# A change to a kernel

A Trainium2 kernel in raw Bass. Each change is traced through the code before it is run; then its result is given, and at the end why.

## The inputs

From the reference program:

~~~python
kernel_name = 'mk_sandwich_d2_jaxref_r8_7b5e5b'
~~~

The reference program's inputs, by name, type and shape:

~~~text
L0_attn_x: float32 [8, 256, 128]
L0_attn_w_qkv: float32 [384, 128]
L0_attn_w_out: float32 [128, 128]
L0_attn_b_out: float32 [128]
L0_attn_norm_g: float32 [1, 16, 1, 1]
L0_attn_norm_b: float32 [1, 16, 1, 1]
L0_ffn_Wqkv: float32 [6, 128, 3072]
L0_ffn_q_scale: float32 [6, 64]
L0_ffn_k_scale: float32 [6, 64]
L0_ffn_Wo: float32 [6, 1024, 128]
L0_ffn_ln_g: float32 [6, 128]
L0_ffn_ln_b: float32 [6, 128]
L0_ffn_W1: float32 [6, 128, 682]
L0_ffn_b1: float32 [6, 682]
L0_ffn_W2: float32 [6, 341, 128]
L0_ffn_b2: float32 [6, 128]
L1_attn_Wq: float32 [128, 128]
L1_attn_Wk: float32 [128, 128]
L1_attn_Wv: float32 [128, 128]
L1_attn_Wo: float32 [128, 128]
L1_attn_rel_emb: float32 [32, 16]
L1_ffn_gate_w: float32 [128, 8]
L1_ffn_gate_b: float32 [8]
L1_ffn_w1: float32 [8, 128, 512]
L1_ffn_b1: float32 [8, 512]
L1_ffn_w2: float32 [8, 512, 128]
L1_ffn_b2: float32 [8, 128]
~~~

## The kernel

This version passes the check below. Parts that the changes do not touch are left out, as marked.

~~~python
from contextlib import ExitStack
import concourse.bass as bass
from concourse import mybir
from concourse.alu_op_type import AluOpType as ALU
ACT = mybir.ActivationFunctionType
F32 = mybir.dt.float32
BF16 = mybir.dt.bfloat16
AX = mybir.AxisListType.X
P = 128
B, S, DIM, H = 8, 256, 128, 16
TOK = B * S
DEPTH = 6
ITEMS = DEPTH * B
DH = 64
PAIRS = H // 2
WIN = 32
# ... lines 17 to 22 left out
KW = WIN + S
WIDTHS = [("ident", P), ("onesm", P), ("blk", P), ("headm", 4), ("onehot", 384), ("neg", 384), ("ones", WIN),
          ("mhalf", H), ("rot", 4 * 2 * DH), ("rope", 4 * S), ("lower", NE * NE), ("upper", NE * NE)]
# ... lines 26 to 28 left out
    COL[_name] = (NCONST, NCONST + _width)
    NCONST += _width
# ... lines 31 to 37 stand in the diff
ORDER1 = [(j, slot - APART1 * j) for slot in range(VISITS1 + APART1 * (GROUPS1 - 1)) for j in range(GROUPS1)
          if 0 <= slot - APART1 * j < VISITS1]
# ... lines 40 to 42 left out
JOBS = [job for y in range(4)
        for job in ((0, range(y, H, 4)), (1, range(y, H // 2, 4)), (1, range(H // 2 + y, H, 4)))]
# ... lines 45 to 47 left out
def wait(eng, s, value):
    if not isinstance(value, int) or value > 0:
        eng.wait_ge(s, value)
def build(nc, a, out):
    ctx = ExitStack()
    with ctx:
        def sb(name, shape, dt=F32):
            return ctx.enter_context(nc.sbuf_tensor(name, shape, dt))
        def sem(name):
            return ctx.enter_context(nc.semaphore(name))
        bank = [ctx.enter_context(nc.psum_tensor(f"bank{i}", [P, 512], F32)) for i in range(3)]
# ... lines 59 to 61 left out
        lnbank = ctx.enter_context(nc.psum_tensor("lnbank", [P, 512], F32))
# ... lines 63 to 65 left out
        def const(name):
            return cst[:, COL[name][0]:COL[name][1]]
        ident, onesm, blk = const("ident"), const("onesm"), const("blk")
# ... lines 69 to 72 left out
        qk = sb("qk", [P, 16, 512])
        work = qk[:, 8:16, :].rearrange("p (k a) n -> p k a n", k=4)
        xin = work[:, 0:2].rearrange("p k a (i m) -> p (k a i) m", m=DIM)
        lnd = sb("lnd", [P, 512])
        lnsq = sb("lnsq", [P, 512])
        lnt = sb("lnt", [P, 512])
        lnv = sb("lnv", [P, 4])
        lnr = sb("lnr", [P, 4])
# ... lines 81 to 93 left out
        xf = sb("xf", [P, S])
# ... lines 95 to 104 left out
        mx = sb("mx", [P, 3, PAIRS])
# ... lines 106 to 110 left out
        qTf = qT[:, :, :].rearrange("p a t -> p (a t)")
# ... lines 112 to 122 left out
        px = sb("px", [P, 2, 512])
# ... lines 124 to 145 left out
        s3wo = wv[:, 0:P]
        s3xn = t1[:, 0, 0:S]
        s3part = qn
        dn, rdn = (sb(n, [P, 2, 2 * H]) for n in ("dn", "rdn"))
        rdw = sb("rdw", [P, 2, 2 * P])
        s3q, s3k = t1[:, 1, 0:S], (t1[:, 1, S:2 * S], t1[:, 0, S:2 * S])
        qm = rotf[:, 0:8 * S].rearrange("p (o y t) -> p o y t", o=2, y=4)
# ... lines 153 to 180 left out
        yn = px[:, 0, :]
        outs = px[:, 1, :]
        ld_tables = sem("ld_tables")
        ld_const, ld_x, ld_s1, ld_vec = sem("ld_const"), sem("ld_x"), sem("ld_s1"), sem("ld_vec")
# ... lines 185 to 197 stand in the diff
        xs_ready = sem("xs_ready")
        p_full, v_full, t_full = sem("p_full"), sem("v_full"), sem("t_full")
        v_even = [sem("v_even0"), sem("v_even1")]
        v_done, t_done = sem("v_done"), sem("t_done")
        sq_done, n2_raw, n2_done, rn_done = sem("sq_done"), sem("n2_raw"), sem("n2_done"), sem("rn_done")
        parts_done, sum_done, rot_done = sem("parts_done"), sem("sum_done"), sem("rot_done")
        sc_full, po_full, hd_full, ct_full = sem("sc_full"), sem("po_full"), sem("hd_full"), sem("ct_full")
        mx_done, sh_done, px_done = sem("mx_done"), sem("sh_done"), sem("px_done")
        seeded = sem("seeded")
        pt_full, pt_done = sem("pt_full"), sem("pt_done")
        ot_full, ot_done = sem("ot_full"), sem("ot_done")
# ... lines 209 to 215 stand in the diff
                                          "ysq", "t", "rs", "out")}
        s1bank = bank + [obank[:, 0, :], obank[:, 1, :], lnbank]
        upbank = (bank[2], bank[3], obank[:, 1, :])
# ... lines 219 to 222 left out
        def _(sp):
# ... lines 224 to 228 left out
            for col, name in enumerate(("L0_attn_norm_g", "L0_attn_norm_b")):
                per_head = a[name].rearrange("o h c d -> h (o c d)")
                sp.dma_start(nrm[:, col:col + 1], bass.AP(per_head.tensor, 0, [[1, H], [0, HD], [1, 1]])).then_inc(ld_s1, 16)
# ... lines 232 to 240 left out
            def load_v(l):
                sp.dma_start(wv[:, :], a["L0_ffn_Wqkv"][l, :, 2 * H * DH:3 * H * DH]).then_inc(ld_v, 16)
# ... lines 243 to 267 left out
            sp.dma_start(gw[:, :], a["L1_ffn_gate_w"]).then_inc(ld_gate, 16)
            sp.dma_start(gb[:, :], a["L1_ffn_gate_b"].partition_broadcast(P)).then_inc(ld_gate, 16)
            sp.dma_start(mb1[:, :, :], a["L1_ffn_b1"].rearrange("e (c p) -> p e c", p=P), allow_slow_non_contiguous=True).then_inc(ld_gate, 16)
            sp.dma_start(mb2[:, :, :].rearrange("p e n -> p (e n)"),
                         a["L1_ffn_b2"].rearrange("e n -> (e n)").partition_broadcast(P)).then_inc(ld_gate, 16)
            def load_xs(t, b, odd):
                if t < B:
                    sp.wait_ge(ln_done, unit1(b // 2, 2) + 1)
# ... lines 276 to 278 left out
                sp.dma_start(xs[0:64, odd, WIN:KW], Z[0:64, b, :]).then_inc(xs_ready, 16)
                sp.dma_start(xs[64:P, odd, WIN + 1:KW], Z[64:P, b, 0:S - 1]).then_inc(xs_ready, 16)
# ... lines 281 to 286 left out
            def layer(l, first, last):
                for n in range(B):
                    t = l * B + n
                    sp.wait_ge(v_done, 4 * t + 1)
# ... lines 291 to 298 left out
                    sp.wait_ge(v_done, 4 * t + 2)
                    spread_values(t, 1, 0)
                    wait(sp, o_full, 4 * t)
# ... lines 302 to 311 left out
                    sp.wait_ge(v_done, 4 * t + 3)
# ... lines 313 to 320 left out
                    sp.wait_ge(v_done, 4 * t + 4)
# ... lines 322 to 324 left out
            sp.dma_start(bias[:, :, :], bass.AP(relu_dram.ap().tensor, 0, [[1, P], [384, H], [1, S]])).then_inc(rel_in, 16)
            for l in range(1, DEPTH - 1):
                layer(l, False, False)
            layer(DEPTH - 1, False, True)
            sp.wait_ge(p_full, 8 * ITEMS)
# ... lines 330 to 336 stand in the diff
            for e in range(NE):
                sp.dma_start(mw2[e // 4][:, e % 4], a["L1_ffn_w2"][e].rearrange("(c p) n -> p c n", p=P)).then_inc(ld_s4, 16)
            outv = out.rearrange("(g b) (i p) m -> g p (b i) m", b=2, p=P)
            for g in range(0, B // 2):
                sp.wait_ge(s4["out"], g + 1)
                sp.dma_start(outv[g], outs.rearrange("p (i m) -> p i m", i=4)).then_inc(stored, 16)
# ... lines 343 to 361 stand in the diff
                mm = nc.tensor.transpose(bank[1][:, c * P:c * P + P], w1raw[:, c, :], ident)
            mm.then_inc(s1["wt"], 1)
            nc.tensor.matmul(bank[2][0:H, 0:384], relv[:, :], const("onehot")[0:WIN, :], start=True, stop=True).then_inc(s3["u"], 1)
# ... lines 365 to 367 left out
            def mean1(src, b):
                nc.tensor.matmul(b[:, :], onesm, src, start=True, stop=True).then_inc(ln_mean, 1)
# ... lines 370 to 379 left out
            def visit1(j, k):
# ... lines 381 to 392 left out
                if k == 4:
                    pe.wait_ge(ln_done, unit1(j, 0) + 1)
# ... lines 395 to 462 left out
            def turn(i, c, s, last=False):
                pe.wait_ge(rot_done, 4 * i + c // 2 + 1)
# ... lines 465 to 470 left out
                mm.then_inc(t_full, 1)
            def values(i, w, odd):
                if w == 0:
                    pe.wait_ge(ld_v, (i // B) * 16 + 16)
                wait(pe, v_done, 4 * i + w)
# ... lines 476 to 480 left out
            def scores(i, k):
# ... lines 482 to 494 left out
                mm.then_inc(sc_full, 1)
# ... lines 496 to 501 left out
            def weigh(i, k):
# ... lines 503 to 515 left out
                mm.then_inc(o_full, 1)
# ... lines 517 to 541 left out
            def contract(i):
                pe.wait_ge(h_done, 3 * i + 3)
                pe.wait_ge(ld_w2, (i // B) * 32 + 32)
                for c in range(3):
                    mm = nc.tensor.matmul(bank[2][:, 0:S], w2[:, c, :], hT[:, c, :], start=(c == 0), stop=(c == 2))
                mm.then_inc(ct_full, 1)
            def step(t, odd, p0, p1, p2, p3=True):
                i, f = t - 1, t - 2
                for s in range(8):
                    if p0:
                        projection(t, s, odd)
                    if s >= LAG and p0:
                        turn(t, s - LAG, s)
# ... lines 555 to 561 stand in the diff
                        scores(i, s // 2 + 1)
                    if s == 6 and p0:
                        scores(t, 0)
                    if s in (2, 4, 6) and p1:
                        turn_out(i, s // 2 - 1)
                    if s == 0 and p2:
                        turn_out(f, 3)
                    if s % 2 == 0 and p1:
                        turn_probs(i, s // 2)
                    if s % 2 == 1 and p1:
                        weigh(i, s // 2)
                    if s in (3, 5, 7) and p0:
                        values(t, s // 2 - 1, odd)
                    if s == 1 and p1:
                        values(i, 3, 1 - odd)
                    if s == 0 and p2:
# ... lines 578 to 592 stand in the diff
            nc.tensor.matmul(bank[4][:, :], ident_bf, maskv[:, 0, :], start=True, stop=True).then_inc(seeded, 1)
            step(0, 0, True, False, False, False)
            step(1, 1, True, True, False, False)
            step(2, 0, True, True, True, False)
            step(3, 1, True, True, True)
# ... lines 598 to 609 stand in the diff
                                              start=True, stop=True)
                else:
                    for n in range(2):
                        mm = nc.tensor.matmul(lnbank[:, n * P:n * P + P], s3xn[:, n * P:n * P + P], s3w[:, 4 * P:5 * P],
                                              start=True, stop=True)
                mm.then_inc(s3["proj"], 1)
            def out3(b):
                pe.wait_ge(s3["ot"], b + 1)
                nc.tensor.matmul(lnbank[:, S:2 * S], s3wo, s3ot, start=True, stop=True).then_inc(s3["y"], 1)
# ... lines 619 to 624 stand in the diff
                    ln_var_pe(S, u + slot // 4)
                if slot in (2, 5):
                    ln_wide_pe(S, u + slot // 5)
                if slot == 3:
# ... lines 629 to 638 stand in the diff
                    wait(pe, s3["v"], min(b + 3, B))
                    ln_mean_pe(s3y, S, u)
                if slot == 10:
                    ln_var_pe(S, u)
                if slot == 11:
                    ln_wide_pe(S, u)
            def scores3(b, odd, y):
                if y == 0:
                    pe.wait_ge(s3["qk"], 2 * b + 2)
                    pe.wait_ge(s3["qm"], b + 1)
                wait(pe, s3["mx"], NJ * b + 3 * y)
# ... lines 650 to 655 left out
                mm.then_inc(s3["full"], 1)
            def turn3(n):
                pe.wait_ge(s3["px"], n + 1)
# ... lines 659 to 681 left out
            def spread_inverses(b):
                pe.wait_ge(s3["rdb"], b + 1)
                pe.wait_ge(s3["raw"], b + 1)
# ... lines 685 to 687 left out
            def step3(b, odd, next_batch, batch_before):
                u = 3 * b + (LN_S3 + 1)
                for m in range(NJ if next_batch else NJ + 4):
# ... lines 691 to 699 left out
                    if next_batch:
                        prepare(b + 1, m, u if batch_before else LN_S3 + 2)
                    if batch_before:
                        finish(b - 1, m, u + 2 if next_batch else u)
                    if m == 3 and batch_before:
# ... lines 705 to 714 stand in the diff
                step3(b, 1, True, True)
                step3(b + 1, 0, True, True)
            step3(B - 1, 1, False, True)
            for slot in range(8, 12):
                finish(B - 1, slot, LN_S4 - 1)
            pe.wait_ge(ld_gate, 64)
            pe.wait_ge(ld_s4, 16 * (NE + 1))
# ... lines 722 to 735 left out
            def down(n):
# ... lines 737 to 739 left out
                ob = (bank[4][:, :], obank[:, 0, :])[n % 2]
                for i in range(4):
                    for c in range(4):
                        mm = nc.tensor.matmul(ob[:, i * P:i * P + P], h1[:, e % 2, c, i * P:i * P + P], mw2[e // 4][:, e % 4, c, :],
                                              start=(c == 0), stop=(c == 3))
                mm.then_inc(s4["of"], 1)
            def gate_in(g):
                pe.wait_ge(ln_done, g + (LN_S4 + 1))
                wait(pe, s4["d"], GATE_OPS * (g - 1) + 1)
                for i in range(4):
                    mm = nc.tensor.matmul(bank[0][:, NE * i:NE * i + NE], s4xn[g % 2][:, i * P:i * P + P], gw[:, :],
                                          start=True, stop=True)
                mm.then_inc(s4["gate"], 1)
                pe.wait_ge(s4["xc"], g + 1)
                wait(pe, s4["xts"], g)
                for i in range(4):
                    mm = nc.tensor.transpose(bank[1][:, i * P:i * P + P], s4x[:, i * P:i * P + P], ident)
# ... lines 757 to 760 left out
            for n in range(4 * NE + 1):
# ... lines 762 to 766 left out
                norm_input(n // NE + 1, n % NE)
                if n % NE == 5 and n // NE + 1 < B // 2:
# ... lines 769 to 777 stand in the diff
            act.wait_ge(ld_s1, 80)
            def square1(j, n):
                act.wait_ge(ln_d, unit1(j, n) + 1)
                nc.scalar.activation(s1d[j], s1c[j], ACT.Square).then_inc(ln_sq, 1)
# ... lines 782 to 809 left out
            def squares(t, s):
                act.wait_ge(p_full, 8 * t + s + 1)
                wait(act, n2_raw, 4 * t + s // 2 - 1)
                nc.scalar.activation(qk[:, square_of(s), :], bank[s % 2][:, :], ACT.Square).then_inc(sq_done, 1)
            def take_values(i, j):
                act.wait_ge(v_full, 4 * i + j + 1)
                if j < 3:
                    wait(act, o_full, 4 * i - 2 + j)
                nc.scalar.copy(vp[:, 2 * j + 1, :, 0:DH], vbank[:, :].rearrange("p (a d) -> p a d", d=DH)).then_inc(v_done, 1)
            def take_turned(i, c, s):
                r, half, kind = c // 4, (c // 2) % 2, c % 2
                act.wait_ge(t_full, 8 * i + c + 1)
                wait(act, sc_full, 4 * i + half - (3 if c in (0, 2) else 1))
                src = bank[(s + 1) % 2][:, :].rearrange("p (a n) -> p a n", a=4)
# ... lines 824 to 830 left out
            def exps(i, k):
                act.wait_ge(sh_done, 4 * i + k + 1)
                wait(act, pt_full, 4 * i + k - 1)
                nc.scalar.activation(px[:, k % 2, :], sh[:, k % 2, :], ACT.Exp).then_inc(px_done, 1)
            def take_probs(i, k):
                act.wait_ge(pt_full, 4 * i + k + 1)
                wait(act, o_full, 4 * i + k - 1)
# ... lines 838 to 845 left out
            def gelu(i, c):
                n = P if c < 2 else FFR
                act.wait_ge(hd_full, 3 * i + c + 1)
                nc.scalar.activation(ge[0:n, c, :], bank[2][0:n, S:2 * S], ACT.Gelu,
                                     bias=b1g[0:n, c, bass.ds(i // B, 1)]).then_inc(ge_done, 1)
            def step(t, odd, p0, p1, p2, p3=True):
                i, f = t - 1, t - 2
                for s in range(8):
# ... lines 854 to 860 stand in the diff
                        take_turned(t, s - LAG, s)
                    if s < LAG and p1:
                        take_turned(i, s + 8 - LAG, s)
                    if s == 7 and p0:
                        exps(t, 0)
                    if s in (5, 6) and p2:
                        gelu(f, s - 5)
                    if s == 1 and p2:
                        act.wait_ge(z1_done, f + 1)
                        nc.scalar.copy(xf[0:64, :], Z[0:64, f % B, :])
                        nc.scalar.copy(xf[64:P, 1:S], Z[64:P, f % B, 0:S - 1]).then_inc(xf_ready, 1)
                    if s in (4, 6) and p0:
                        take_values(t, s // 2 - 2)
                    if s in (0, 2) and p1:
                        take_values(i, s // 2 + 2)
                    if s in (2, 4, 6) and p1:
                        take_out(i, s // 2 - 1)
                    if s == 0 and p2:
                        take_out(f, 3)
                    if s % 2 == 0 and p1:
# ... lines 881 to 886 stand in the diff
            step(1, 1, True, True, False, False)
            step(2, 0, True, True, True, False)
            step(3, 1, True, True, True)
# ... lines 890 to 901 stand in the diff
                        .then_inc(s3["v"], 1)
            def finish(b, slot, u):
                if slot == 8:
                    act.wait_ge(s3["y"], b + 1)
                    nc.scalar.copy(s3y, lnbank[:, S:2 * S]).then_inc(s3["ys"], 1)
                if slot == 9:
                    ln_sq_act(S, u)
            def take_turned3(n):
                act.wait_ge(s3["ptf"], n + 1)
                wait(act, s3["pv"], n - 1)
                nc.scalar.copy(pT[:, n % 2, :], bank[2][:, :]).then_inc(s3["pts"], 1)
            def exps3(b, m):
# ... lines 914 to 916 left out
                act.wait_ge(s3["mx"], n + 1)
                wait(act, s3["ptf"], n - 2)
                if m == 0:
                    wait(act, s3["rdn"], b - 1)
# ... lines 921 to 924 left out
                last.then_inc(s3["px"], 1)
            def take_raw(b):
                act.wait_ge(s3["pv"], NJ * b + NJ)
                wait(act, s3["ot"], b)
                nc.scalar.copy(s3raw.rearrange("p (r t) -> p r t", r=2),
                               bank[b % 2][:, 0:S].rearrange("p (r t) -> p r t", r=2)[:, :, ::-1]).then_inc(s3["raw"], 1)
            def step3(b, odd, next_batch, batch_before):
                u = 3 * b + (LN_S3 + 1)
                for m in range(NJ if next_batch else NJ + 4):
# ... lines 934 to 938 left out
                    if next_batch:
                        prepare(b + 1, 1 - odd, m - 1, u if batch_before else LN_S3 + 2)
                    if m == 3 and batch_before:
                        take_raw(b - 1)
                    if m == 15:
# ... lines 944 to 952 stand in the diff
                step3(b + 1, 0, True, True)
            step3(B - 1, 1, False, True)
            for slot in range(8, 12):
                finish(B - 1, slot, LN_S4 - 1)
            act.wait_ge(ld_gate, 64)
# ... lines 958 to 961 left out
            def squares_out(g):
                act.wait_ge(s4["t"], TAIL_OPS * g + 3)
                nc.scalar.activation(ysq, yc, ACT.Square).then_inc(s4["ysq"], 1)
            def turned_tokens(g):
                act.wait_ge(s4["xt"], g + 1)
                wait(act, s4["out"], g - 1)
                nc.scalar.copy(s4xt[g % 2], bank[1][:, :]).then_inc(s4["xts"], 1)
# ... lines 969 to 974 left out
            for n in range(4 * NE * (B // 2)):
# ... lines 976 to 985 left out
                if c == 3 and g + 1 < B // 2:
                    if e == 2:
                        ln_sq_act(512, g + 1 + LN_S4)
# ... lines 989 to 992 left out
                        gate_exps(g + 1)
            squares_out(B // 2 - 1)
# ... lines 995 to 1010 stand in the diff
            nc.vector.memset(xf[:, :], 0.0)
            nc.vector.memset(kT[:, :, :], 0.0).then_inc(cleared, 1)
# ... lines 1013 to 1018 left out
            tt(uh[:, :], bank[2][0:H, 0:384], const("neg")[0:H, :], ALU.add).then_inc(s3["ub"], 1)
            def centre1(src, j, n, b):
                dve.wait_ge(ln_mean, unit1(j, n) + 1)
                tt(s1c[j], src, b[:, :], ALU.subtract).then_inc(ln_d, 1)
            def eps1(j, n, b):
                dve.wait_ge(ln_var, unit1(j, n) + 1)
                nc.vector.tensor_scalar(s1lnv[:, j, :], b[:, 0:8].rearrange("p (i o) -> p i o", o=2)[:, :, 0],
                                        1e-5, None, ALU.add).then_inc(ln_eps, 1)
            def out1(dst, j, n, b):
                dve.wait_ge(ln_wide, unit1(j, n) + 1)
                tt(dst, s1c[j], b[:, :], ALU.mult).then_inc(ln_done, 1)
            def visit1(j, k):
# ... lines 1031 to 1038 left out
                if k == 6:
                    dve.wait_ge(s1["g"], j + 1)
                    tt(s1bd[j], two[:, :].rearrange("p (c n) -> p c n", c=4), blk.unsqueeze(1).broadcast_to([P, 4, P]), ALU.mult)
                    nc.vector.tensor_scalar(s1bv[:, j, :], one[:, 0:4].rearrange("p (b o) -> p b o", o=2)[:, :, 0], nrm[:, 1:2], None,
                                            ALU.mult).then_inc(s1["bd"], 1)
                if k == 7:
                    dve.wait_ge(s1["u"], j + 1)
                    tt(s1a[j], s1b[j], one[:, :], ALU.mult).then_inc(s1["pr"], 1)
# ... lines 1047 to 1049 left out
                if k == 9:
# ... lines 1051 to 1053 left out
                    tt(s1f[j], s1b[j], s1c[j], ALU.mult).then_inc(s1["qg"], 1)
# ... lines 1055 to 1058 left out
                if k == 14:
                    out1(s1e[j], j, 1, one)
                    dve.wait_ge(ln_done, unit1(j, 1) + 1)
                    tt(x, x, s1e[j], ALU.add).then_inc(s1["x1"], 1)
# ... lines 1063 to 1090 left out
            dve.wait_ge(ln_done, LN_S2)
# ... lines 1092 to 1096 left out
            def parts(t, c):
                r, kind = c // 4, c % 2
                dve.wait_ge(sq_done, 8 * t + c + 1)
                wait(dve, t_full, 8 * t + c - 7)
# ... lines 1101 to 1103 left out
                tt(qk[:, both, :].rearrange("p o (h d) -> p o h d", d=DH),
                   heads(bank[c % 2][:, :]).unsqueeze(1).broadcast_to([P, 2, PAIRS, DH]),
                   table.broadcast_to([P, 2, PAIRS, DH]), ALU.mult).then_inc(parts_done, 1)
            def norms(t, m):
                lo = square_of(2 * m)
                wait(dve, rn_done, 4 * t + m - 1)
                red(n2[:, m % 2, :], qk[:, lo:lo + 2, :].rearrange("p a (h d) -> p (a h) d", d=DH), AX, ALU.add).then_inc(n2_raw, 1)
            def by_pair(ap):
                return ap.rearrange("p (q o n) -> p o q n", o=2, n=DH)
            def shift_scores(i, k):
                dve.wait_ge(sc_full, 4 * i + k + 1)
# ... lines 1115 to 1119 left out
                tt(by_pair(sh[:, k % 2, :]), sc, m.unsqueeze(3).broadcast_to([P, 2, 4, DH]), ALU.subtract).then_inc(sh_done, 1)
# ... lines 1121 to 1126 left out
            def divide_out(i, k):
                b = k % 2
                dve.wait_ge(o_full, 4 * i + k + 1)
# ... lines 1130 to 1134 left out
                tt(by_pair(ao[:, b, :]), o[:, :, :, 0:DH], r.unsqueeze(3).broadcast_to([P, 2, 4, DH]),
                   ALU.mult).then_inc(ao_done, 1)
            def add_attention(i):
                dve.wait_ge(po_full, i + 1)
                z = Z[:, i % B, :]
# ... lines 1140 to 1146 stand in the diff
                l = bass.ds(i // B, 1)
                n = P if c < 2 else FFR
                dve.wait_ge(ge_done, 3 * i + c + 1)
                nc.vector.scalar_tensor_tensor(out=hT[0:n, c, :], in0=bank[2][0:n, 0:S], scalar=b1a[0:n, c, l],
                                               in1=ge[0:n, c, :], op0=ALU.add, op1=ALU.mult).then_inc(h_done, 1)
            def add_feed_forward(i):
                dve.wait_ge(ct_full, i + 1)
                z = Z[:, i % B, :]
                nc.vector.scalar_tensor_tensor(out=z, in0=bank[2][:, 0:S], scalar=b2c[:, bass.ds(i // B, 1)], in1=z, op0=ALU.add,
                                               op1=ALU.add).then_inc(z_ready, 1)
            def step(t, odd, p0, p1, p2, p3=True):
                i, f = t - 1, t - 2
                for s in range(8):
                    if s == 0 and p3:
                        add_feed_forward(t - 3)
# ... lines 1162 to 1170 stand in the diff
                        parts(t, s)
                    if s == 6 and p2:
                        gate(f, 1)
                    if s in (0, 2, 4) and p1:
                        shift_scores(i, s // 2 + 1)
                    if s == 4 and p2:
                        scale_norm(f)
                    if s in (0, 2, 4) and p1:
                        seed(i, s // 2 + 1)
                    if s == 6 and p0:
                        shift_scores(t, 0)
                        seed(t, 0)
                    if s % 2 == 1 and p0:
                        norms(t, s // 2)
                    if s == 5 and p2:
# ... lines 1186 to 1191 stand in the diff
            step(3, 1, True, True, True)
# ... lines 1193 to 1201 stand in the diff
                    ln_d_dve(Z[:, b, :], S, u)
                if slot in (1, 4):
# ... lines 1204 to 1216 stand in the diff
                    dve.wait_ge(s3["proj"], 3 * b + n + 1)
                    tt(s3part[:, n, :], lnbank[:, :], const("rope")[:, 512 * n:512 * n + 512], ALU.mult).then_inc(s3["part"], 1)
                    dve.wait_ge(s3["part"], 2 * b + n + 1)
                    if n == 0:
                        wait(dve, s3["qm"], b)
                    tt((s3q, s3k[odd])[n], s3part[:, n, 0:S], s3part[:, n, S:2 * S], ALU.add).then_inc(s3["qk"], 1)
            def finish(b, slot, u):
                x = X[:, b, :]
                if slot == 9:
                    ln_d_dve(s3y, S, u)
                if slot == 10:
# ... lines 1228 to 1234 stand in the diff
                r, heads = JOBS[m]
                w = P * (r + 1)
                dve.wait_ge(s3["full"], 4 * b + m // 3 + 1)
                wait(dve, s3["px"], n - 2)
                for x, h in enumerate(heads):
                    last = nc.vector.tensor_tensor_reduce(out=s3sh[n % 3][:, x * w:x * w + w], in0=quad[:, h // 4, P * r:P * r + w],
                                                          in1=bias[:, h, S - w:S], scale=-1.0, scalar=3e38, op0=ALU.add,
                                                          op1=ALU.min, accum_out=mx[:, n % 3, x:x + 1])
                last.then_inc(s3["mx"], 1)
            def invert(b):
                dve.wait_ge(s3["px"], NJ * b + NJ)
                nc.vector.reciprocal(rdn[:, b % 2, :], dn[:, b % 2, :]).then_inc(s3["rdn"], 1)
                dve.wait_ge(s3["rdn"], b + 1)
                wait(dve, s3["rdw"], b - 1)
                nc.vector.tensor_copy(rdw[:, b % 2, :].rearrange("p (h d) -> p h d", d=HD),
                                      rdn[:, b % 2, :].unsqueeze(2).broadcast_to([P, 2 * H, HD])).then_inc(s3["rdb"], 1)
            def divide3(b):
                dve.wait_ge(s3["rdw"], b + 1)
                wait(dve, s3["y"], b)
                tt(s3ot.rearrange("p (r t) -> p r t", r=2), s3raw.rearrange("p (r t) -> p r t", r=2),
                   bank[b % 2][:, 0:S].rearrange("p (r t) -> p r t", r=2)[:, :, ::-1], ALU.mult).then_inc(s3["ot"], 1)
            def step3(b, odd, next_batch, batch_before):
                u = 3 * b + (LN_S3 + 1)
                for m in range(NJ if next_batch else NJ + 4):
# ... lines 1259 to 1266 left out
                    if next_batch:
                        prepare(b + 1, 1 - odd, m, u if batch_before else LN_S3 + 2)
                    if batch_before:
                        finish(b - 1, m, u + 2 if next_batch else u)
                    if m == 3 and batch_before:
# ... lines 1272 to 1280 stand in the diff
                step3(b, 1, True, True)
                step3(b + 1, 0, True, True)
            step3(B - 1, 1, False, True)
            for slot in range(8, 12):
                finish(B - 1, slot, LN_S4 - 1)
            dve.wait_ge(ld_gate, 64)
# ... lines 1287 to 1341 left out
            def result(g):
# ... lines 1343 to 1346 left out
                tt(outs, yn, s4xt[g % 2], ALU.add).then_inc(s4["out"], 1)
# ... lines 1348 to 1374 left out
        def _(pool):
# ... lines 1376 to 1378 left out
            def rotate(t, m):
# ... lines 1380 to 1384 left out
                swapped = qk[:, lo:lo + 2, :].rearrange(halves, o=2, d=DH // 2)[:, :, ::-1, :]
                tt(direct, direct, swapped, ALU.add).then_inc(sum_done, 1)
# ... lines 1387 to 1389 left out
                tt(rn[:, m % 2, :], n2m[:, :], const("mhalf"), ALU.pow).then_inc(rn_done, 1)
                pool.wait_ge(sum_done, 4 * t + m + 1)
# ... lines 1392 to 1400 stand in the diff
            def step(t, odd, p0, p1, p2, p3=True):
                for m in range(4):
# ... lines 1403 to 1409 stand in the diff
            step(3, 1, True, True, True)
            for t in range(4, ITEMS - 1, 2):
# ... lines 1412 to 1421 stand in the diff
                nc.gpsimd.tensor_scalar(dst[:, :, 0, :], src[:, :, 1, :], -1.0, None, ALU.mult)
                last = nc.gpsimd.tensor_copy(dst[:, :, 1, :], src[:, :, 0, :])
            last.then_inc(s3["w"], 1)
            def mask_q(b, odd):
                pool.wait_ge(s3["qk"], 2 * b + 1)
                wait(pool, s3["full"], 4 * b - 4)
# ... lines 1428 to 1431 left out
                last.then_inc(s3["qm"], 1)
            def step3(b, next_batch, batch_before):
                u = 3 * b + (LN_S3 + 1)
                if next_batch:
                    for n in range(2):
                        inverse_deviations(S, (u if batch_before else LN_S3 + 2) + n)
                    mask_q(b + 1, (b + 1) % 2)
                if batch_before:
# ... lines 1440 to 1446 stand in the diff
            step3(B - 1, False, True)
            inverse_deviations(S, LN_S4 - 1)
            def root(g):
                pool.wait_ge(s4["t"], TAIL_OPS * g + 5)
                tt(rs[:, :], st[:, 3, :], const("mhalf")[:, 0:4], ALU.pow).then_inc(s4["rs"], 1)
            inverse_deviations(512, LN_S4)
            for g in range(B // 2):
# ... lines 1454 to 1456 left out
                tt(acc[:, :], oms[:, 0, :], oms[:, 1, :], ALU.add).then_inc(s4["acc"], 1)
                if g + 1 < B // 2:
                    inverse_deviations(512, g + 1 + LN_S4)
                for e in range(2, NE):
                    pool.wait_ge(s4["om"], NE * g + e + 1)
                    pool.wait_ge(s4["acc"], (NE - 1) * g + e - 1)
                    tt(acc[:, :], acc[:, :], oms[:, e % 2, :], ALU.add).then_inc(s4["acc"], 1)
            root(B // 2 - 1)
def constants():
# ... lines 1466 to 1513 left out
    first[0:WIN] = np.tile(own_first(np.where(key < 0, -1e30, hidden)), (1, PAIRS))
# ... lines 1515 to 1535 left out
~~~

## The check

Each version is built for the chip and then run in the instruction-level simulator with its race detector on. The run must end, and the outputs must be finite and agree with the reference within bounds. A version can fail by a data race, a semaphore race, a deadlock, NaN or inf, wrong values, a read of memory that it has not written, or a refusal by the build. The simulator fills memory that was never written with NaN and refuses most reads of bytes that still belong to an earlier tile. The race detector takes semaphore waits and drains, with what follows from them, as order. Queue order serves between TensorE's matmuls and transposes, except in the row-tile case below; on another engine it does not order a compute instruction's write after an earlier compute instruction's read, whatever the distance. It also counts as data races, when nothing orders them, two engines on one PSUM bank and 32-partition quadrant, reads included; two matmuls from different row tiles of one tiling mode into one bank and quadrant; and two Pool instructions in which different Q7 cores both read or both write the same 16 partitions, the cores being counted from each operand's start partition. A wait on an engine's compute instruction covers its earlier compute instructions. Most reads of SBUF or PSUM bytes last written under another tensor's name are refused, padding included.

## Change 1, to the kernel above

~~~diff
--- before.py
+++ after.py
@@ -31,7 +31,7 @@
 EARLY = COL["rot"][0]
 LN_S1 = 0
 LN_S2 = LN_S1 + 3 * (B // 2)
-LN_S3 = LN_S2 + ITEMS
+LN_S3 = 0
 LN_S4 = LN_S3 + 3 * B
 GROUPS1, VISITS1, APART1 = B // 2, 18, 2
 NORMS1 = (1, 12, 15)
@@ -185,13 +185,15 @@
         ld_qk = [[sem(f"ld_{n}{half}") for half in range(2)] for n in "qk"]
         ld_v = sem("ld_v")
         ld_o, ld_w1, ld_w2 = sem("ld_o"), sem("ld_w1"), sem("ld_w2")
-        ld_s3, ld_s4, ld_gate = sem("ld_s3"), sem("ld_s4"), sem("ld_gate")
+        ld_s3, ld_wo3, ld_s4, ld_gate = sem("ld_s3"), sem("ld_wo3"), sem("ld_s4"), sem("ld_gate")
         rel_in = sem("rel_in")
         stored = sem("stored")
         vp_cleared = sem("vp_cleared")
         cleared, tab_done, masks_cast = sem("cleared"), sem("tab_done"), sem("masks_cast")
         ln_mean, ln_d, ln_sq, ln_var, ln_eps, ln_rstd, ln_wide, ln_done = (
             sem("ln_" + n) for n in ("mean", "d", "sq", "var", "eps", "rstd", "wide", "done"))
+        late_mean, late_d, late_sq, late_var, late_eps, late_rstd, late_wide, late_done = (
+            sem("late_" + n) for n in ("mean", "d", "sq", "var", "eps", "rstd", "wide", "done"))
         s1 = {n: sem("s1_" + n) for n in ("wt", "wts", "xt", "x", "qkv", "sb", "kv", "sb2", "g", "bd", "u", "pr", "n2",
                                           "n2m", "nr", "rn", "qg", "o", "os", "y", "ys", "x1")}
         z_ready = sem("z_ready")
@@ -209,7 +211,7 @@
         o_full, rd_done, ao_done = sem("o_full"), sem("rd_done"), sem("ao_done")
         z1_done, xf_ready, ffn_in = sem("z1_done"), sem("xf_ready"), sem("ffn_in")
         ge_done, h_done = sem("ge_done"), sem("h_done")
-        s3 = {n: sem("s3_" + n) for n in ("w", "proj", "part", "qk", "qm", "v", "full", "mx", "px", "rdn", "raw",
+        s3 = {n: sem("s3_" + n) for n in ("w", "clear", "proj", "part", "qk", "qm", "v", "full", "mx", "px", "rdn", "raw",
                                           "rdb", "rdw", "ptf", "pts", "pv", "ot", "y", "ys", "u", "ub")}
         x2_ready, x3_ready = sem("x2_ready"), sem("x3_ready")
         s4 = {n: sem("s4_" + n) for n in ("gate", "xc", "xt", "xts", "d", "ex", "hf", "relu", "of", "ofr", "om", "acc",
@@ -330,7 +332,7 @@
             for k, name in ((0, "L1_attn_Wq"), (2, "L1_attn_Wk"), (4, "L1_attn_Wv")):
                 sp.dma_start(s3w[:, k * P:k * P + P], a[name]).then_inc(ld_s3, 16)
             sp.wait_ge(v_full, 4 * ITEMS)
-            sp.dma_start(s3wo, a["L1_attn_Wo"]).then_inc(ld_s3, 16)
+            sp.dma_start(s3wo, a["L1_attn_Wo"]).then_inc(ld_wo3, 16)
             sp.wait_ge(o_full, 4 * ITEMS)
             sp.wait_ge(parts_done, 8 * ITEMS)
             sp.dma_start(mw1, a["L1_ffn_w1"].rearrange("e m f -> m e f")).then_inc(ld_s4, 16)
@@ -343,19 +345,32 @@
             sp.wait_ge(stored, 16 + 16 * (B // 2))
         @block.tensor
         def _(pe):
-            def ln_mean_pe(src, w, u, b=lnbank):
+            def ffn_ln_mean_pe(src, w, u):
                 wait(pe, ln_done, u)
-                nc.tensor.matmul(b[:, 0:w], onesm, src, start=True, stop=True).then_inc(ln_mean, 1)
-            def ln_var_pe(w, u, b=lnbank):
+                nc.tensor.matmul(bank[2][:, 0:w], onesm, src, start=True, stop=True).then_inc(ln_mean, 1)
+            def ffn_ln_var_pe(w, u):
                 pe.wait_ge(ln_sq, u + 1)
                 for i in range(w // P):
-                    mm = nc.tensor.matmul(b[:, 2 * i:2 * i + 2], lnsq[:, i * P:i * P + P], onesm[:, 0:2], start=True, stop=True)
+                    mm = nc.tensor.matmul(bank[2][:, 2 * i:2 * i + 2], lnsq[:, i * P:i * P + P], onesm[:, 0:2], start=True, stop=True)
                 mm.then_inc(ln_var, 1)
-            def ln_wide_pe(w, u, b=lnbank):
+            def ffn_ln_wide_pe(w, u):
                 pe.wait_ge(ln_rstd, u + 1)
                 for i in range(w // P):
-                    mm = nc.tensor.transpose(b[:, i * P:i * P + P], lnr[:, i:i + 1].broadcast_to([P, P]), ident)
+                    mm = nc.tensor.transpose(bank[2][:, i * P:i * P + P], lnr[:, i:i + 1].broadcast_to([P, P]), ident)
                 mm.then_inc(ln_wide, 1)
+            def ln_mean_pe(src, w, u):
+                wait(pe, late_done, u)
+                nc.tensor.matmul(lnbank[:, 0:w], onesm, src, start=True, stop=True).then_inc(late_mean, 1)
+            def ln_var_pe(w, u):
+                pe.wait_ge(late_sq, u + 1)
+                for i in range(w // P):
+                    mm = nc.tensor.matmul(lnbank[:, 2 * i:2 * i + 2], lnsq[:, 2 * S - w + i * P:2 * S - w + i * P + P], onesm[:, 0:2], start=True, stop=True)
+                mm.then_inc(late_var, 1)
+            def ln_wide_pe(w, u):
+                pe.wait_ge(late_rstd, u + 1)
+                for i in range(w // P):
+                    mm = nc.tensor.transpose(lnbank[:, i * P:i * P + P], lnr[:, 4 - w // P + i:5 - w // P + i].broadcast_to([P, P]), ident)
+                mm.then_inc(late_wide, 1)
             pe.wait_ge(ld_const, 32)
             pe.wait_ge(ld_s1, 80)
             for c in range(4):
@@ -555,7 +570,7 @@
                     if s < LAG and p1:
                         turn(i, s + 8 - LAG, s, not p0)
                     if s == 4 and p2:
-                        ln_wide_pe(S, LN_S2 + f, bank[2])
+                        ffn_ln_wide_pe(S, LN_S2 + f)
                     if s == 6 and p2:
                         hidden(f, 1)
                     if s in (0, 2, 4) and p1:
@@ -578,15 +593,17 @@
                         project_out(f)
                     if s == 1 and p2:
                         pe.wait_ge(xf_ready, f + 1)
-                        ln_mean_pe(xf[:, :], S, LN_S2 + f, bank[2])
+                        ffn_ln_mean_pe(xf[:, :], S, LN_S2 + f)
                     if s == 2 and p2:
-                        ln_var_pe(S, LN_S2 + f, bank[2])
+                        ffn_ln_var_pe(S, LN_S2 + f)
                     if s == 5 and p2:
                         hidden(f, 0)
                     if s == 6 and p2:
                         hidden(f, 2)
                     if s == 7 and p2:
                         contract(f)
+                    if not p0 and 3 <= 8 * (t - ITEMS) + s < 12:
+                        prepare(0, 8 * (t - ITEMS) + s - 3, LN_S3)
             pe.wait_ge(masks_cast, 1)
             pe.wait_ge(ln_done, LN_S2)
             nc.tensor.matmul(bank[3][:, :], ident_bf, maskv[:, 0, :], start=True, stop=True)
@@ -598,12 +615,10 @@
             for t in range(4, ITEMS - 1, 2):
                 step(t, 0, True, True, True)
                 step(t + 1, 1, True, True, True)
-            step(ITEMS, 0, False, True, True)
-            step(ITEMS + 1, 1, False, False, True)
             def project3(b, k, u):
                 wait(pe, s3["part"], 2 * b + k)
                 if k == 0:
-                    pe.wait_ge(ln_done, u + 2)
+                    pe.wait_ge(late_done, u + 2)
                 if k < 2:
                     for n in range(2):
                         mm = nc.tensor.matmul(lnbank[:, n * S:n * S + S], s3w[:, (2 * k + n) * P:(2 * k + n) * P + P], s3xn,
@@ -619,6 +634,8 @@
             def prepare(b, slot, u):
                 if slot == 0:
                     pe.wait_ge(z_ready, b + (ITEMS + 1))
+                    if b == 0:
+                        pe.wait_ge(v_done, 4 * ITEMS)
                     wait(pe, s3["v"], b)
                     ln_mean_pe(Z[:, b, :], S, u)
                 if slot in (1, 4):
@@ -629,10 +646,13 @@
                     pe.wait_ge(x2_ready, b + 1)
                     ln_mean_pe(X[:, b, :], S, u + 1)
                 if slot in (6, 7, 8):
+                    if b == 0 and slot == 6:
+                        pe.wait_ge(ld_s3, 16 * 3)
+                        pe.wait_ge(s3["w"], 1)
                     project3(b, slot - 6, u)
             def finish(b, slot, u):
                 if slot == 8:
-                    pe.wait_ge(ln_done, u)
+                    pe.wait_ge(late_done, u)
                     out3(b)
                 if slot == 9:
                     pe.wait_ge(s3["ys"], b + 1)
@@ -705,10 +725,9 @@
                         spread_inverses(b - 1)
                     if m == 15:
                         spread_inverses(b)
-            pe.wait_ge(ld_s3, 16 * 4)
-            pe.wait_ge(s3["w"], 1)
-            for slot in range(9):
-                prepare(0, slot, LN_S3)
+            step(ITEMS, 0, False, True, True)
+            step(ITEMS + 1, 1, False, False, True)
+            pe.wait_ge(ld_wo3, 16)
             scores3(0, 0, 0)
             step3(0, 0, True, False)
             for b in range(1, B - 2, 2):
@@ -769,9 +788,12 @@
                     gate_in(n // NE + 1)
         @block.scalar
         def _(act):
-            def ln_sq_act(w, u):
+            def ffn_ln_sq_act(w, u):
                 act.wait_ge(ln_d, u + 1)
                 nc.scalar.activation(lnsq[:, 0:w], lnd[:, 0:w], ACT.Square).then_inc(ln_sq, 1)
+            def ln_sq_act(w, u):
+                act.wait_ge(late_d, u + 1)
+                nc.scalar.activation(lnsq[:, 2 * S - w:2 * S], lnd[:, 2 * S - w:2 * S], ACT.Square).then_inc(late_sq, 1)
             act.wait_ge(ld_const, 32)
             act.wait_ge(s1["wt"], 1)
             nc.scalar.copy(w1t, bank[1][:, :]).then_inc(s1["wts"], 1)
@@ -854,7 +876,7 @@
                     if s == 7 and p2:
                         gelu(f, 2)
                     if s == 2 and p2:
-                        ln_sq_act(S, LN_S2 + f)
+                        ffn_ln_sq_act(S, LN_S2 + f)
                     if p0:
                         squares(t, s)
                     if s >= LAG and p0:
@@ -881,6 +903,8 @@
                         take_probs(i, s // 2)
                     if s in (0, 2, 4) and p1:
                         exps(i, s // 2 + 1)
+                    if not p0 and 3 <= 8 * (t - ITEMS) + s < 12:
+                        prepare(0, 0, 8 * (t - ITEMS) + s - 3, LN_S3)
             act.wait_ge(cleared, 1)
             act.wait_ge(ld_vec, 16 * 11)
             step(0, 0, True, False, False, False)
@@ -890,12 +914,11 @@
             for t in range(4, ITEMS - 1, 2):
                 step(t, 0, True, True, True)
                 step(t + 1, 1, True, True, True)
-            step(ITEMS, 0, False, True, True)
-            step(ITEMS + 1, 1, False, False, True)
             def prepare(b, odd, slot, u):
                 if slot in (0, 3):
                     ln_sq_act(S, u + slot // 3)
                 if slot == 8:
+                    act.wait_ge(s3["clear"], 1)
                     act.wait_ge(s3["proj"], 3 * b + 3)
                     wait(act, s3["pv"], NJ * b - NJ)
                     nc.scalar.copy(vs[:, odd, :, :, WIN - HD:WIN], lnbank[:, 0:2 * P].rearrange("p (i h d) -> p i h d", i=2, h=H))\
@@ -944,9 +967,8 @@
                         take_raw(b)
                     if 2 <= n <= NJ * B + 1:
                         take_turned3(n - 2)
-            act.wait_ge(s3["w"], 1)
-            for slot in range(9):
-                prepare(0, 0, slot, LN_S3)
+            step(ITEMS, 0, False, True, True)
+            step(ITEMS + 1, 1, False, False, True)
             step3(0, 0, True, False)
             for b in range(1, B - 2, 2):
                 step3(b, 1, True, True)
@@ -995,16 +1017,26 @@
         @block.vector
         def _(dve):
             tt, red = nc.vector.tensor_tensor, nc.vector.tensor_reduce
-            def ln_d_dve(src, w, u, b=lnbank):
+            def ffn_ln_d_dve(src, w, u):
                 dve.wait_ge(ln_mean, u + 1)
-                tt(lnd[:, 0:w], src, b[:, 0:w], ALU.subtract).then_inc(ln_d, 1)
-            def ln_eps_dve(w, u, b=lnbank):
+                tt(lnd[:, 0:w], src, bank[2][:, 0:w], ALU.subtract).then_inc(ln_d, 1)
+            def ffn_ln_eps_dve(w, u):
                 dve.wait_ge(ln_var, u + 1)
-                nc.vector.tensor_scalar(lnv[:, 0:w // P], b[:, 0:2 * (w // P)].rearrange("p (i o) -> p i o", o=2)[:, :, 0],
+                nc.vector.tensor_scalar(lnv[:, 0:w // P], bank[2][:, 0:2 * (w // P)].rearrange("p (i o) -> p i o", o=2)[:, :, 0],
                                         1e-5, None, ALU.add).then_inc(ln_eps, 1)
-            def ln_out_dve(dst, w, u, b=lnbank):
+            def ffn_ln_out_dve(dst, w, u):
                 dve.wait_ge(ln_wide, u + 1)
-                tt(dst, lnd[:, 0:w], b[:, 0:w], ALU.mult).then_inc(ln_done, 1)
+                tt(dst, lnd[:, 0:w], bank[2][:, 0:w], ALU.mult).then_inc(ln_done, 1)
+            def ln_d_dve(src, w, u):
+                dve.wait_ge(late_mean, u + 1)
+                tt(lnd[:, 2 * S - w:2 * S], src, lnbank[:, 0:w], ALU.subtract).then_inc(late_d, 1)
+            def ln_eps_dve(w, u):
+                dve.wait_ge(late_var, u + 1)
+                nc.vector.tensor_scalar(lnv[:, 4 - w // P:4], lnbank[:, 0:2 * (w // P)].rearrange("p (i o) -> p i o", o=2)[:, :, 0],
+                                        1e-5, None, ALU.add).then_inc(late_eps, 1)
+            def ln_out_dve(dst, w, u):
+                dve.wait_ge(late_wide, u + 1)
+                tt(dst, lnd[:, 2 * S - w:2 * S], lnbank[:, 0:w], ALU.mult).then_inc(late_done, 1)
             nc.vector.memset(w2[:, 2, :], 0.0)
             nc.vector.memset(hT[:, 2, :], 0.0)
             nc.vector.memset(xs[:, :, :], 0.0)
@@ -1140,7 +1172,7 @@
                 tt(z, z, bank[2][:, 0:S], ALU.add).then_inc(z1_done, 1)
             def scale_norm(i):
                 l = bass.ds(i // B, 1)
-                ln_out_dve(lnt[:, 0:S], S, LN_S2 + i, bank[2])
+                ffn_ln_out_dve(lnt[:, 0:S], S, LN_S2 + i)
                 dve.wait_ge(ln_done, i + (LN_S2 + 1))
                 nc.vector.tensor_scalar(lnt[:, S:2 * S], lnt[:, 0:S], lng[:, l], lnb[:, l], ALU.mult, ALU.add).then_inc(ffn_in, 1)
             def gate(i, c):
@@ -1162,9 +1194,9 @@
                     if s == 1 and p2:
                         add_attention(f)
                     if s == 3 and p2:
-                        ln_eps_dve(S, LN_S2 + f, bank[2])
+                        ffn_ln_eps_dve(S, LN_S2 + f)
                     if s == 2 and p2:
-                        ln_d_dve(xf[:, :], S, LN_S2 + f, bank[2])
+                        ffn_ln_d_dve(xf[:, :], S, LN_S2 + f)
                     if s == 7 and p2:
                         gate(f, 2)
                     if p0:
@@ -1186,6 +1218,8 @@
                         gate(f, 0)
                     if s % 2 == 1 and p1:
                         divide_out(i, s // 2)
+                    if not p0 and 3 <= 8 * (t - ITEMS) + s < 12:
+                        prepare(0, 0, 8 * (t - ITEMS) + s - 3, LN_S3)
             step(0, 0, True, False, False, False)
             step(1, 1, True, True, False, False)
             step(2, 0, True, True, True, False)
@@ -1193,9 +1227,6 @@
             for t in range(4, ITEMS - 1, 2):
                 step(t, 0, True, True, True)
                 step(t + 1, 1, True, True, True)
-            step(ITEMS, 0, False, True, True)
-            step(ITEMS + 1, 1, False, False, True)
-            step(ITEMS + 2, 0, False, False, False)
             def prepare(b, odd, slot, u):
                 x = X[:, b, :]
                 if slot == 0:
@@ -1204,13 +1235,15 @@
                     ln_eps_dve(S, u + slot // 4)
                 if slot == 2:
                     ln_out_dve(lnt[:, 0:S], S, u)
-                    dve.wait_ge(ln_done, u + 1)
+                    dve.wait_ge(late_done, u + 1)
                     tt(x, x, lnt[:, 0:S], ALU.add).then_inc(x2_ready, 1)
                 if slot == 3:
                     dve.wait_ge(x2_ready, b + 1)
                     ln_d_dve(x, S, u + 1)
                 if slot == 5:
                     wait(dve, s3["v"], b)
+                    if b == 0:
+                        dve.wait_ge(rot_done, 4 * ITEMS)
                     ln_out_dve(s3xn, S, u + 1)
                 if slot in (6, 7):
                     n = slot - 6
@@ -1228,7 +1261,7 @@
                     ln_eps_dve(S, u)
                 if slot == 11:
                     ln_out_dve(lnt[:, 0:S], S, u)
-                    dve.wait_ge(ln_done, u + 1)
+                    dve.wait_ge(late_done, u + 1)
                     tt(x, x, lnt[:, 0:S], ALU.add).then_inc(x3_ready, 1)
             def shift3(b, m):
                 n = NJ * b + m
@@ -1272,9 +1305,10 @@
                         divide3(b - 1)
                     if m == 15:
                         divide3(b)
+            step(ITEMS, 0, False, True, True)
+            step(ITEMS + 1, 1, False, False, True)
+            step(ITEMS + 2, 0, False, False, False)
             dve.wait_ge(rel_in, 16)
-            for slot in range(9):
-                prepare(0, 0, slot, LN_S3)
             shift3(0, 0)
             step3(0, 0, True, False)
             for b in range(1, B - 2, 2):
@@ -1392,9 +1426,12 @@
                 pool.wait_ge(rn_done, 4 * t + m + 1)
                 whole = pair.rearrange("p a (h d) -> p (a h) d", d=DH)
                 tt(whole, whole, rn[:, m % 2, :].unsqueeze(2).broadcast_to([P, H, DH]), ALU.mult).then_inc(rot_done, 1)
-            def inverse_deviations(w, u):
+            def ffn_inverse_deviations(w, u):
                 pool.wait_ge(ln_eps, u + 1)
                 tt(lnr[:, 0:w // P], lnv[:, 0:w // P], const("mhalf")[:, 0:w // P], ALU.pow).then_inc(ln_rstd, 1)
+            def inverse_deviations(w, u):
+                pool.wait_ge(late_eps, u + 1)
+                tt(lnr[:, 4 - w // P:4], lnv[:, 4 - w // P:4], const("mhalf")[:, 0:w // P], ALU.pow).then_inc(late_rstd, 1)
             for j, n in UNITS1:
                 pool.wait_ge(ln_eps, unit1(j, n) + 1)
                 tt(s1lnr[:, j, :], s1lnv[:, j, :], const("mhalf")[:, 0:4], ALU.pow).then_inc(ln_rstd, 1)
@@ -1403,7 +1440,7 @@
                     if p0:
                         rotate(t, m)
                     if m == 0 and p2:
-                        inverse_deviations(S, t - 2 + LN_S2)
+                        ffn_inverse_deviations(S, t - 2 + LN_S2)
             step(0, 0, True, False, False, False)
             step(1, 1, True, True, False, False)
             step(2, 0, True, True, True, False)
@@ -1412,10 +1449,7 @@
                 step(t, 0, True, True, True)
                 step(t + 1, 1, True, True, True)
             step(ITEMS, 0, False, True, True)
-            step(ITEMS + 1, 1, False, False, True)
-            pool.wait_ge(o_full, 4 * ITEMS)
-            nc.gpsimd.memset(qTf[:, 0:4 * H * WIN], 0.0)
-            pool.wait_ge(ld_s3, 16 * 4)
+            pool.wait_ge(ld_s3, 16 * 3)
             for k in (0, 2):
                 src = s3w[:, k * P:k * P + P].rearrange("p (h o d) -> p h o d", o=2, d=HD // 2)
                 dst = s3w[:, k * P + P:k * P + 2 * P].rearrange("p (h o d) -> p h o d", o=2, d=HD // 2)
@@ -1440,7 +1474,11 @@
                     inverse_deviations(S, u + 2 if next_batch else u)
             for n in range(2):
                 inverse_deviations(S, LN_S3 + n)
+            pool.wait_ge(sc_full, 4 * ITEMS)
+            nc.gpsimd.memset(qTf[:, 0:4 * H * WIN], 0.0).then_inc(s3["clear"], 1)
+            pool.wait_ge(t_full, 8 * ITEMS)
             mask_q(0, 0)
+            step(ITEMS + 1, 1, False, False, True)
             step3(0, True, False)
             for b in range(1, B - 1):
                 step3(b, True, True)
~~~

### Trace

1. Hunks in order, no judgement.
- `LN_S3` becomes 0, so `LN_S4 = LN_S3 + 3 * B` becomes 24.
- New semaphores `ld_wo3`, the eight `late_*`, `s3["clear"]`.
- SP: the Wo load counts on `ld_wo3`.
- PE: LN helpers split: `ffn_*` on bank[2] with `ln_*`, the plain ones on lnbank with `late_*` and the top columns of lnsq/lnr.
- PE: `step` calls `prepare(0, slot, LN_S3)` at positions 3 to 11; the last two steps move down; waits on `v_done`, `ld_s3`, `s3["w"]` and `late_done` are added.
- ACT: same split and interleave; slot 8 waits on `s3["clear"]`; the `s3["w"]` wait goes.
- DVE: same split for lnd and lnv; waits on `late_done`, and `rot_done` at slot 5.
- Pool: helper split; the qTf memset moves after the two inverse deviations, behind `sc_full`; `mask_q(0, 0)` runs behind `t_full`, before `step(ITEMS + 1)`.

2. Which slots land where? ITEMS = 48. For t = 48, s = 3..7 give slots 0..4; for t = 49, s = 0..3 give slots 5..8. Position 16 (DVE's t = 50) is outside. `prepare` is defined before those step calls on all three engines, so the names resolve.

3. Is lnbank free at slot 0? The added `pe.wait_ge(v_done, 4 * ITEMS)` is 192. ACT reaches it with `take_values(47, 3)` at t = 48, s = 2, fed by PE's `values(47, 3)` at s = 1. PE waits at the end of s = 3, so what ACT needs from PE is already issued. The line binding vbank is left out; if it names lnbank, this wait covers it.

4. Do the two LN units share bytes? With w = 256, ffn uses lnd and lnsq columns 0:256, late uses 256:512; lnv and lnr split 0:2 and 2:4. With w = 512 the late slices start at 0, as before. The shared piece is `lnt[:, 0:S]`. At t = 48, s = 4, `scale_norm(46)` reads it for `ffn_in`; slot 2 rewrites it at s = 5. In between, `gate(46, 0)` waits `ge_done`, which follows gelu and `hidden(46, 0)`; `hidden`'s body is left out, but it consumes `ffn_in`'s output. In the other direction, slot 3's `dve.wait_ge(x2_ready, b + 1)` covers slot 2's read before `scale_norm(47)` rewrites at t = 49, s = 4. Both directions are ordered.

5. Can Pool hang? After `step(48)` it waits `ld_s3` 48 (SP's three weight loads), `late_eps` 1 and 2 (DVE slots 1 and 4, both in t = 48), `sc_full` 192 (PE t = 48, s = 4), `t_full` 384 (PE t = 48, s = 3), then `s3["qk"]` 1 (DVE slot 6, t = 49, s = 1). Only then does it wait for `ln_eps` of item 47, set at t = 49, s = 3. PE needs that `ln_rstd` at s = 4, after slot 8. ACT's `s3["clear"]` wait is at t = 49, s = 3, and the memset needs nothing later. No cycle shows.

6. Stage 3 operands: `s3xn`, in t1, is written after `rot_done` 192. `s3part = qn` is written at slot 6, after DVE has waited `sc_full` for `scores(47, 3)`, which on PE follows every turn. `qm`, in rotf, is written after `t_full` 384. The Wo load has its own count and is waited before stage 3's `out3`. `late_done` at `project3` is 2 for b = 0, the two norms of `prepare`. These hold on the printed lines.

7. The moved count: which waits still name `ln_done` with late indices? Stage 3's `project3`, `finish` and slot 2 were changed to `late_done`. In stage 4, `gate_in` stands outside every hunk:
`pe.wait_ge(ln_done, g + (LN_S4 + 1))`
Before the change, `LN_S2` = 12, `LN_S3` = 60, `LN_S4` = 84, so g = 0 waited for 85: the stage 4 norm itself. Now `LN_S4` = 24 and the wait is for 25, 26, 27, 28 at g = 0..3. `ln_done` is incremented only by stage 1's 12 norms and the 48 `ffn_ln_out_dve` calls, so it ends at 60. The wait is met during stage 2, long before.

8. Does another wait order the read? `gate_in` goes on with `wait(pe, s4["d"], GATE_OPS * (g - 1) + 1)`, which for g = 0 is not positive for any GATE_OPS of at least 1 and so emits nothing. Then the matmul reads `s4xn[g % 2]`. The norm that feeds it is late unit 24: Pool's `inverse_deviations(512, LN_S4)` now goes by `late_eps`, and `ln_out_dve` increments `late_done`. PE's last part in that norm is `ln_wide_pe`, whose completion DVE needs before it can multiply into the destination, so PE's own queue position cannot stand for DVE's write. The `s4["xc"]` wait comes after the gate matmuls. The call of `gate_in(0)` and the DVE tail are left out, but no printed line puts a wait on DVE's output between.

9. Consequence at g = 0: PE issues the gate matmuls while DVE may still be reading lnbank and writing `s4xn[0]`. The Trainium skill states that the engines run in parallel and synchronise only through semaphores, so nothing orders this write and read. For g = 1..3 the `ln_done` wait is equally empty; `s4["d"]` there counts group g - 1's gating, which does not name the new norm.

10. Weighing: steps 2 to 6 close, and the late stages outside the hunks keep the old counter. The unordered pair on `s4xn` exists on every schedule, which the race detector reports. Stale contents could also give wrong values, or a refused read if those bytes were last written under another name, but the binding of `s4xn` is left out. The forecast is a data race between DVE's stage 4 norm output and PE's gate matmul.

Verdict before the run: it fails with a data race (chance of passing: 5 in 100).

### Result

The version failed with a data race.

~~~text
RaceCondition: Single-core race (core 0)
WRITE(qk) without proper synchronization with prior op READ(qk) which is PE instruction #18617, but this WRITE is only synchronized with PE instructions through #18616.
Prior Instruction I-24454 :  PE Matmult wait:S[ln_done]>=25 out=[dt.float32@bank0_set:[[512, 128], [1, 8]]] in=[dt.float32@gw_set:[[8, 128], [1, 8]], dt.float32@qk_set+6144:[[8192, 128], [1, 128]]] start_tensor_calc=True stop_tensor_calc=True tile_size=(128, 128) tile_position=(0, 0) 
Current Instruction I-37528 : DVE TensorTensor wait:S[late_wide]>=25 out=[dt.float32@qk_set+6144:[[8192, 128], [1, 512]]] in=[dt.float32@lnd_set:[[512, 128], [1, 512]], dt.float32@lnbank_set:[[512, 128], [1, 512]]] op=AluOpType.mult  update:S[late_done]++1
~~~

## Trying a fix

Steps 7 to 9 found this fault. The message's PE matmul reading `gw` and `qk` is `gate_in(0)`, released by `ln_done` at 25; the DVE write to `qk`, waiting for `late_wide` 25, is the stage 4 norm, late unit 24, whose completion counts on `late_done`.

~~~diff
--- before.py
+++ after.py
@@ -764,5 +764,5 @@
                 mm.then_inc(s4["of"], 1)
             def gate_in(g):
-                pe.wait_ge(ln_done, g + (LN_S4 + 1))
+                pe.wait_ge(late_done, g + (LN_S4 + 1))
                 wait(pe, s4["d"], GATE_OPS * (g - 1) + 1)
                 for i in range(4):
~~~

Late units 0 to 23 serve stage 3 and 24 to 27 stage 4, so `late_done` at 25 + g names exactly the norm that `gate_in(g)` reads, and its total of 28 can be reached. DVE's product precedes the gate matmul, so no cycle shows. The remaining risk is another old `ln_done` wait in the left-out stage 4 lines, or a stage 3 overlap that the first race hid. Chance of passing: 80 in 100.

The patched version passed the check.

The run confirms that the stage 4 gate read is now ordered behind the norm and that the interleave of stage 3's preparation with stage 2's last steps passes; the patched version was not run on a chip. The patch cures the fault: `late_done` >= 25 + g names the norm that `gate_in(g)` reads. No other printed wait needs mending.

## Why change 1 failed

The deciding rule is in the check and the Trainium skill: engines are ordered only through semaphores, and a wait orders a read after a write only if its count cannot be reached before that write is done. Before the change, `gate_in(0)` waited for `ln_done` >= 85, which the stage 4 norm itself supplied. A chip would be exposed too: the matmul can read `s4xn` before the norm is stored (not run).

The trace in hindsight. The forecast was right. Step 7 decided it by the two counts and step 8 by finding no other order. Step 8 rested on the unprinted call of `gate_in(0)` and the DVE tail; the message settles that the write is unordered. Step 3 left the binding of vbank open, and steps 4 and 6 leaned on left-out bodies; the patched version, which keeps the interleave, raises no complaint there.

To carry over. When a counter is split in two and its base constants are renumbered, look up every wait that uses the old name or the constant, also outside the diff, and check that its threshold still cannot be reached before the work that the wait must follow is done.
